# A change to a kernel

A Trainium2 kernel in raw Bass. Each change is traced through the code before it is run; then its result is given, and at the end why.

## The inputs

The reference program's inputs, by name, type and shape:

~~~text
x: float32 [4, 128, 64, 64]
L0_conv_Wq: float32 [128, 128]
L0_conv_bq: float32 [128]
L0_conv_Wk: float32 [128, 128]
L0_conv_bk: float32 [128]
L0_conv_Wv: float32 [128, 128]
L0_conv_bv: float32 [128]
L0_conv_Wo: float32 [128, 128]
L0_conv_bo: float32 [128]
L0_conv_gamma: float32 [128]
L0_conv_beta: float32 [128]
L1_conv_conv_spatial_w: float32 [128, 128, 3, 3]
L1_conv_conv_spatial_b: float32 [128]
L1_conv_conv_spectral_w: float32 [256, 256, 1, 1]
L1_conv_conv_spectral_b: float32 [256]
L1_conv_in_proj_w: float32 [512, 128]
L1_conv_conv1d_w: float32 [256, 1, 4]
L1_conv_conv1d_b: float32 [256]
L1_conv_x_proj_w: float32 [40, 256]
L1_conv_dt_proj_w: float32 [256, 8]
L1_conv_dt_proj_b: float32 [256]
L1_conv_A_log: float32 [256, 16]
L1_conv_D: float32 [256]
L1_conv_out_proj_w: float32 [128, 256]
~~~

## The kernel

This version passes the check below. Parts that the changes do not touch are left out, as marked.

~~~python
import numpy as np
import concourse.bass as bass
import concourse.mybir as mybir
from contextlib import ExitStack
F32, F32R = mybir.dt.float32, mybir.dt.float32r
ACT = mybir.ActivationFunctionType
ALU = mybir.AluOpType
AX = mybir.AxisListType
B, C, H, W = 4, 128, 64, 64
L = H * W
HEADS = 4
D = C // HEADS
SCALE = D ** -0.5
CH = 512
NCH = L // CH
NT = L // 128
PAIRS = NT // 2
QUADS = NT // 4
LN_EPS = 1e-5
LN_EXP = "natural_log_exp_and_others"
PARTS = 3 * D
SHIFT = PARTS + 2
def pipelined(e, n, depth, emit):
    lead = depth - 1 + (depth - 1) % 2
    for step in range(lead):
        emit(step, step % 2, [s for s in range(depth) if 0 <= step - s < n])
    with e.Fori(lead // 2, n // 2) as k:
        for r in range(2):
            emit(k * 2 + r, r, list(range(depth)))
    for step in range(n, n + depth - 1):
        emit(step, step % 2, [s for s in range(depth) if 0 <= step - s < n])
def clear(nc, sems):
    def part(e, n):
        for s in sems[n::4]:
            e.sem_clear(s)
    with nc.Block() as block:
        @block.vector
        def _(dve):
            part(dve, 0)
        @block.scalar
        def _(act):
            part(act, 1)
        @block.tensor
        def _(pe):
            part(pe, 2)
        @block.gpsimd
        def _(pool):
            part(pool, 3)
def layer0(nc, x, w, z_ext, nb=B):
    qk_split = nc.dram_tensor("qk_split", [2, 2, C, L], F32, kind="Internal").ap()
    with ExitStack() as ctx:
        def sb(name, shape, dt=F32):
            return ctx.enter_context(nc.sbuf_tensor(name, shape, dt))
        names = []
        def sem(name):
            s = ctx.enter_context(nc.semaphore(name))
            names.append(s)
            return s
        ps = ctx.enter_context(nc.psum_tensor("ps", [128, 8, CH], F32))
        w_sb = sb("w_sb", [C, 4, C])
# ... lines 61 to 80 left out
        def work(i):
            if i < 8:
                return exps[:, i // 2, CH * (i % 2):CH * (i % 2) + CH]
            i -= 8
            return split_buf[:, i // 4, i // 2 % 2, i % 2, :].bitcast(F32)
        loaded = sem("loaded")
        made = sem("made")
# ... lines 88 to 104 left out
            def _(pool):
                pool.memset(heads_out[:, 0, 0:W], 0.0).then_inc(zero_ready, 1)
                pool.memset(ones_d[:, :], 1.0)
                pool.memset(eps[:, :], LN_EPS)
                pool.memset(ones_c[:, :], 1.0 / C)
            @block.vector
            def _(dve):
                for buf in range(2):
                    nc.vector.memset(k_st[PARTS:128, buf, :].bitcast(F32), 1.0)
                dve.wait_ge(loaded, 16 * (12 + 2 * B))
                for r in range(0, 128, D):
                    nc.vector.tensor_copy(sel_o[r:r + D, :], id_sb[r:r + D, r:r + D])
# ... lines 117 to 123 left out
        def load_split(sp, head, i, c0, c1, done):
            for n, part in enumerate(((0, 1, 0), (0, 0, 1))[i]):
                sp.dma_start((q_st, k_st)[i][D * n:D * n + D, head % 2, c0 * CH:c1 * CH].bitcast(F32),
                             qk_split[i, part, D * head:D * head + D, c0 * CH:c1 * CH]).then_inc(done, 16)
        def project(b):
            with nc.Block() as block:
# ... lines 130 to 138 left out
                    def load(c, r):
                        sp.wait_ge(x_used, c + 1)
                        sp.dma_start(xc(r), x[b, :, bass.ts(c, CH)]).then_inc(x_in[r], 16)
                    def store(c, r):
                        sp.wait_ge(split_ready, c + 3)
                        for i in range(2):
                            for part in range(2):
                                sp.dma_start(qk_split[i, part, :, bass.ts(c, CH)], hilo(r, i, part).bitcast(F32)
                                             ).then_inc((st_even, st_odd)[r], 16)
# ... lines 148 to 162 left out
                def _(pe):
                    with pe.Fori(0, NCH // 4) as k:
                        for n in range(4):
# ... lines 166 to 169 left out
                            for i in range(2):
                                nc.tensor.matmul(ps[:, 3 * r + i, :], w_sb[:, i, :], xc(n),
                                                 start=True, stop=True).then_inc(q_proj, 1)
                            for j in range(CH // 128):
                                last = nc.tensor.matmul(ps[:, 3 * r + 2, 128 * j:128 * j + 128],
                                                        xc(n)[:, 128 * j:128 * j + 128], w_sb[:, 2, :],
                                                        start=True, stop=True)
                            last.then_inc(x_used, 1)
                @block.scalar
# ... lines 179 to 221 left out
        def attend(h, nxt):
            MAX_BANK, EXP_BANK, OUT_BANK, DEN_BANK = 0, 3, 6, 7
            buf, nbuf = (h or 0) % 2 if h is not None else None, nxt % 2 if nxt is not None else None
            def over_chunks(e, part, lead=None):
                if lead:
                    lead()
                with e.Fori(0, NCH // 2 - 1) as k:
                    for r in range(2):
                        part(k * 2 + r, r)
                for r in range(2):
                    part(NCH - 2 + r, r)
            def pair_sum(u):
                return split_buf[:, u // 4 % 2, u // 2 % 2, u % 2, :].bitcast(F32)
            def free_from(c, t):
                return c * NT + (t if t > 1 else t + 1)
            with nc.Block() as block:
                @block.sync
# ... lines 239 to 246 left out
                    def preload():
                        if h is not None:
                            sp.wait_ge(sexp_ready, NCH * NT)
                        for i in range(2):
                            load_split(sp, nxt + 1, i, 0, 1, first_loaded)
# ... lines 252 to 254 left out
                    def store_den(c):
                        sp.wait_ge(den_read, c + 2)
                        row = c * 16 + 4 * h
                        sp.dma_start(denom[row:row + 4, :], den_parts[::D, :]).then_inc(den_stored, 16)
# ... lines 259 to 275 left out
                def _(pe):
                    def max_tile(c, r, t):
                        if t and t % (CH // 128) == 0:
                            pe.wait_ge(q_piece[t // (CH // 128)], 48)
                        if t == 0 and r:
                            pe.wait_ge(k_rest, 48)
                        pe.wait_ge(smax_done, free_from(c, t))
                        nc.tensor.matmul(ps[:, MAX_BANK + t % 3, :], q_st[0:PARTS, nbuf, 128 * t:128 * t + 128],
                                         k_st[0:PARTS, nbuf, bass.ts(c, CH)], start=True, stop=True).then_inc(smax_ready, 1)
                    def exp_tile(c, t):
                        pe.wait_ge(exp_done, free_from(c, t))
                        nc.tensor.matmul(ps[:, EXP_BANK + t % 3, :], k_st[0:SHIFT, buf, 128 * t:128 * t + 128],
                                         q_st[0:SHIFT, buf, bass.ts(c, CH)], start=True, stop=True).then_inc(sexp_ready, 1)
                    def scores(c, r, v):
                        for t in range(4 * v, 4 * v + 4):
                            if nxt is not None:
                                max_tile(c, r, t)
                            if h is not None:
                                exp_tile(c, t)
                    def transpose_max():
                        pe.wait_ge(mneg_ready, 1)
                        nc.tensor.transpose(ps[0:NT, 0, 0:128], mneg[:, :], id_sb[:, :]).then_inc(mt_ready, 1)
# ... lines 298 to 317 left out
                    def part(c, r):
                        for v in range(QUADS):
                            if v + 1 < QUADS:
                                scores(c, r, v + 1)
                            elif not isinstance(c, int) or c + 1 < NCH:
                                scores(c + 1, 1 - r, 0)
                            if h is not None:
                                attn_v(c, r, v)
# ... lines 326 to 329 left out
                def _(act):
                    if h is None:
                        return
                    act.sem_inc(exp_done, 2)
                    act.sem_inc(out_read, 1)
                    def read_out(c):
                        act.wait_ge(av_done, c * PAIRS + PAIRS + 4)
                        nc.scalar.copy(heads_out[:, h, bass.ts(c, CH)], ps[:, OUT_BANK, :]).then_inc(out_read, 1)
                    def part(c, r):
                        for t in range(NT):
                            act.wait_ge(sexp_ready, c * NT + t + 1)
                            u, half = t // 2, t % 2
                            if half == 0:
                                act.wait_ge(av_done, c * PAIRS + u + 1)
                                act.wait_ge(summed, c * PAIRS + u + 5)
                            nc.scalar.activation(exps[:, u % 4, CH * half:CH * half + CH], ps[:, EXP_BANK + t % 3, :],
                                                 ACT.Exp, scale=SCALE).then_inc(exp_done, 1)
                            if t == 3 and (not isinstance(c, int) or c > 0):
                                read_out(c - 1)
# ... lines 349 to 355 left out
                def _(pool):
                    if h is None:
                        return
                    pool.sem_inc(av_done, 4)
                    pool.sem_inc(summed, 8)
                    pool.sem_inc(sum_used, 8)
                    with pool.Fori(0, NCH) as c:
                        for u in range(PAIRS):
                            pool.wait_ge(exp_done, c * NT + 2 * u + 4)
                            pool.wait_ge(sum_used, c * PAIRS + u + 1)
                            pool.tensor_tensor(pair_sum(u), exps[:, u % 4, 0:CH], exps[:, u % 4, CH:2 * CH], ALU.add).then_inc(summed, 1)
                @block.vector
                def _(dve):
# ... lines 369 to 372 left out
                    def read_den(c):
                        dve.wait_ge(sum_used, c * PAIRS + PAIRS + 8)
                        dve.wait_ge(den_stored, c * 16 + 16)
                        nc.vector.tensor_copy(den_parts[:, :], ps[:, DEN_BANK, :]).then_inc(den_read, 1)
                    def part(c, r):
                        for t in range(NT):
                            if nxt is not None:
                                dve.wait_ge(smax_ready, c * NT + t + 1)
                                nc.vector.tensor_reduce(mpart[:, c, t:t + 1], ps[:, MAX_BANK + t % 3, :], AX.X, ALU.max).then_inc(smax_done, 1)
                            if t == 3 and h is not None and (not isinstance(c, int) or c > 0):
                                read_den(c - 1)
# ... lines 384 to 388 left out
                    if nxt is not None:
                        dve.wait_ge(smax_done, NCH * NT + 2)
                        nc.vector.tensor_reduce(mneg[:, :], mpart[:, :, :].rearrange("p c t -> p t c"), AX.X, ALU.max,
                                                negate=True).then_inc(mneg_ready, 1)
                        dve.wait_ge(mt_ready, 1)
                        nc.vector.tensor_copy(mrow[:, 0, :], ps[0:NT, 0, 0:128]).then_inc(mrow_hi, 1)
# ... lines 395 to 399 left out
        def take_v():
            with nc.Block() as block:
                @block.vector
                def _(dve):
                    nc.vector.tensor_copy(v_cur[:, :, :, :], v_next[:, :, :, :])
# ... lines 405 to 410 left out
        def finish(b):
            X_IN, RECIP, NORMED, Y, CENTRED, SQUARE, RSTD = range(7)
            buf = lambda what, r: work(2 * what + r)
            Z, SCALED = range(2)
            with nc.Block() as block:
                @block.sync
                def _(sp):
                    sp.sem_inc(y_ready, 2)
                    with sp.Fori(0, NCH // 2) as k:
                        for r in range(2):
                            c = k * 2 + r
                            sp.wait_ge(y_ready, c + 1)
                            sp.dma_start(buf(X_IN, r), x[b, :, bass.ts(c, CH)]).then_inc((x_even, x_odd)[r], 16)
                    for i in range(2):
                        sp.wait_ge(z_ready, (NCH // 2, NCH)[i])
                        sp.dma_start(z_ext[b, :, W + i * L // 2:W + (i + 1) * L // 2], heads_out[:, Z, i * L // 2:(i + 1) * L // 2]
                                     ).then_inc(z_stored, 16)
                    sp.wait_ge(z_stored, 32)
                @block.tensor
                def _(pe):
                    for step in range(NCH + 3):
                        c = step
                        if c < NCH:
                            if c:
                                pe.wait_ge(log_d, c)
                            nc.tensor.matmul(ps[:, 1, :], sel_d[:, c, :], denom[:, :], start=True, stop=True).then_inc(d_ready, 1)
                            pe.wait_ge(normed, c + 2)
                            for h in range(HEADS):
                                ins = nc.tensor.matmul(ps[D * h:D * h + D, 0, :], sel_o[:, :],
                                                       heads_out[:, h, c * CH:c * CH + CH], start=True, stop=True)
                            ins.then_inc(o_ready, 1)
                        c, r = step - 1, (step - 1) % 2
                        if 0 <= c < NCH:
                            pe.wait_ge(normed, c + 3)
                            pe.wait_ge(y_ready, c + 1)
                            nc.tensor.matmul(ps[:, 2 + r, :], w_sb[:, 3, :], buf(NORMED, r), start=True, stop=True).then_inc(wo_ready, 1)
                        c, r = step - 2, step % 2
                        if 0 <= c < NCH:
                            pe.wait_ge(y_ready, c + 3)
                            pe.wait_ge(centred, c + 1)
                            nc.tensor.matmul(ps[:, 4 + r, :], ones_c[:, :], buf(Y, r), start=True, stop=True).then_inc(mean_ready, 1)
                        c, r = step - 3, (step - 3) % 2
                        if 0 <= c < NCH:
                            pe.wait_ge(squared, c + 1)
                            pe.wait_ge(rstd_ready, c + 1)
                            nc.tensor.matmul(ps[:, 6 + r, :], ones_c[:, :], buf(SQUARE, r), start=True, stop=True).then_inc(var_ready, 1)
                @block.scalar
                def _(act):
                    act.sem_inc(rstd_ready, 2)
                    nc.scalar.preload_act_table_set(LN_EXP)
                    def emit(step, par, stages):
                        if 0 in stages:
                            c, r = step, par
                            act.wait_ge(d_ready, c + 1)
                            act.wait_ge(normed, c + 1)
                            nc.scalar.activation(buf(RECIP, r), ps[:, 1, :], ACT.Ln).then_inc(log_d, 1)
                            act.wait_ge(log_d, c + 1)
                            nc.scalar.activation(buf(RECIP, r), buf(RECIP, r), ACT.Exp, scale=-1.0).then_inc(recip_d, 1)
                        if 2 in stages:
                            c, r = step - 2, par
                            act.wait_ge(centred, c + 3)
                            nc.scalar.activation(buf(SQUARE, r), buf(CENTRED, r), ACT.Square).then_inc(squared, 1)
                        if 3 in stages:
                            c, r = step - 3, (par - 3) % 2
                            act.wait_ge(var_ready, c + 1)
                            act.wait_ge(scaled, c + 1)
                            nc.scalar.activation(buf(RSTD, r), ps[:, 6 + r, :], ACT.Ln, bias=eps[:, 0:1]).then_inc(log_v, 1)
                            act.wait_ge(log_v, c + 1)
                            nc.scalar.activation(buf(RSTD, r), buf(RSTD, r), ACT.Exp, scale=-0.5).then_inc(rstd_ready, 1)
                        if 4 in stages:
                            c = step - 4
                            act.wait_ge(scaled, c + 3)
                            nc.scalar.activation(heads_out[:, Z, bass.ts(c, CH)], heads_out[:, SCALED, bass.ts(c, CH)], ACT.Identity,
                                                 bias=bias[:, 4:5], scale=bias[:, 3:4]).then_inc(z_ready, 1)
                    pipelined(act, NCH, 5, emit)
                @block.vector
                def _(dve):
# ... lines 488 to 490 left out
                    def emit(step, par, stages):
                        if 0 in stages:
                            c, r = step, par
                            dve.wait_ge(o_ready, c + 1)
                            dve.wait_ge(recip_d, c + 1)
                            nc.vector.tensor_tensor(buf(NORMED, r), ps[:, 0, :], buf(RECIP, r), ALU.mult).then_inc(normed, 1)
                        if 1 in stages:
                            c, r = step - 1, (par - 1) % 2
                            dve.wait_ge((x_even, x_odd)[r], (c - r) * 8 + 16)
                            dve.wait_ge(wo_ready, c + 1)
                            nc.vector.scalar_tensor_tensor(buf(Y, r), ps[:, 2 + r, :], bias[:, 2:3], buf(X_IN, r), ALU.add, ALU.add
                                                           ).then_inc(y_ready, 1)
                        if 2 in stages:
                            c, r = step - 2, par
                            dve.wait_ge(mean_ready, c + 1)
                            dve.wait_ge(scaled, c + 1)
                            nc.vector.tensor_tensor(buf(CENTRED, r), buf(Y, r), ps[:, 4 + r, :], ALU.subtract).then_inc(centred, 1)
                        if 3 in stages:
                            c, r = step - 3, (par - 3) % 2
                            dve.wait_ge(rstd_ready, c + 3)
                            nc.vector.tensor_tensor(heads_out[:, SCALED, bass.ts(c, CH)], buf(CENTRED, r), buf(RSTD, r), ALU.mult
                                                    ).then_inc(scaled, 1)
                    pipelined(dve, NCH, 4, emit)
            clear(nc, finish_sems)
        def batch(b, last):
            take_v()
            for h in range(HEADS):
                if h == HEADS - 1:
                    if not last:
                        project(b + 1)
                    attend(h, None if last else 0)
                else:
                    attend(h, h + 1)
            finish(b)
        project(0)
        attend(None, 0)
        if nb > 1:
            with nc.Fori(0, nb - 1) as b:
                batch(b, False)
        batch(nb - 1, True)
def denominators():
    m = np.zeros((128, NCH, HEADS, D), np.float32)
    for c in range(NCH):
        for h in range(HEADS):
            m[16 * c + 4 * h:16 * c + 4 * h + 4, c, h] = 1
    return m.reshape(128, NCH, 128)
ST = 16
GC = 128 // ST
INNER = 2 * C
LC = 512
STEPS = L // LC
ROWS = LC // W
HALO = (ROWS + 2) * W
GROUPS = INNER // GC
RANK = 8
def layer1(nc, z_ext, w, out, nb=B):
    NIT = nb * STEPS
    with ExitStack() as ctx:
        def sb(name, shape, dt=F32):
            return ctx.enter_context(nc.sbuf_tensor(name, shape, dt))
        names = []
        def sem(name):
            s = ctx.enter_context(nc.semaphore(name))
            names.append(s)
            return s
        ps = ctx.enter_context(nc.psum_tensor("ps1", [128, 8, CH], F32))
        DT_BANK, U_BANK, Y_BANK, O_BANK, ITEM_BANK = 0, 2, 4, 5, 6
        win = sb("win", [C, 2 * INNER])
        wtap = sb("wtap", [C, 4, INNER])
        wxd = sb("wxd", [128, 2, 128])
        wdt = sb("wdt", [128, INNER])
        sel_b = sb("sel_b", [128, 128])
        sel_c = sb("sel_c", [128, 128])
        sel_g = sb("sel_g", [128, 8, 128], F32R)
        sel_y = sb("sel_y", [128, 4, 32])
        wconv = sb("wconv", [C, 9, C])
        wspec = sb("wspec", [C, 4, C])
        wmix = sb("wmix", [C, 4, C])
        hilb = sb("hilb", [128, 128])
        wout = sb("wout", [128, 2, C])
        cols = sb("cols", [128, 9])
        a_neg = sb("a_neg", [128, GROUPS])
        carry = sb("carry", [128, STEPS + 1, GROUPS])
        row0 = sb("row0", [128, STEPS, W])
        hil0 = sb("hil0", [128, W])
        za = sb("za", [128, 2, HALO])
        zp = sb("zp", [128, 2, ROWS + 2, W + 2])
        zj = sb("zj", [128, 2, LC])
        xs = sb("xs", [128, 2, 2, LC])
        gz = sb("gz", [128, 2, 2, LC])
        s_dt = sb("s_dt", [128, 2, 4, LC], F32R)
        s_u = sb("s_u", [128, 2, 4, LC], F32R)
        b_rep = sb("b_rep", [128, 2, LC])
        c_rep = sb("c_rep", [128, 2, LC])
        g_t = sb("g_t", [128, 2, LC])
        o_sb = sb("o_sb", [128, 2, LC])
        stage_j = sb("stage_j", [128, ROWS, W])
        edt = sb("edt", [128, 2, LC])
        dt = sb("dt", [128, 2, LC])
        ux = sb("ux", [128, 2, LC])
        xd = sb("xd", [128, LC])
        yt = sb("yt", [128, 2, LC])
        NDA, NBU, NHH, NHC = 8, 4, 8, 8
        d_a = sb("d_a", [128, NDA, LC])
        b_u = sb("b_u", [128, NBU, LC])
        hh = sb("hh", [128, NHH, LC])
        hc = sb("hc", [128, NHC, LC])
        loaded, mixed, a_exp, carry_zero, row_zero, halved = [sem(n) for n in (
            "loaded1", "mixed", "a_exp", "carry_zero", "row_zero", "halved")]
        NLOAD = 15 * 16
        with nc.Block() as block:
            @block.sync
            def _(sp):
                for dst, src in (
                        (win[:, :], w["win"]), (xs[:, :, :, :].rearrange("p a b c -> p (a b c)")[:, 0:4 * INNER],
                                                w["taps"].rearrange("(o k) e -> o (k e)", o=1).to_broadcast([C, 4 * INNER])),
                        (wxd[:, :, :], w["wxd"]), (wdt[:, :], w["wdt"]), (sel_b[:, :], w["sel_b"]), (sel_c[:, :], w["sel_c"]),
                        (hh[:, 0:2, :].rearrange("p a b -> p (a b)"), w["sel_g"]), (sel_y[:, :, :], w["sel_y"]),
                        (wconv[:, :, :], w["wconv"]), (wspec[:, :, :], w["wspec"]), (hilb[:, :], w["hilb"]),
                        (hil0[:, :], w["hil0"].to_broadcast([128, W])), (wout[:, :, :], w["wout"]), (cols[:, :], w["cols"]),
                        (a_neg[:, :], w["a_log"])):
                    sp.dma_start(dst, src).then_inc(loaded, 16)
                sp.wait_ge(loaded, NLOAD)
            @block.gpsimd
            def _(pool):
                pool.memset(zp[:, :, :, :], 0.0)
                pool.memset(carry[:, :, :], 0.0)
                pool.memset(row0[:, :, :], 0.0).then_inc(row_zero, 1)
            @block.scalar
            def _(act):
                act.wait_ge(loaded, NLOAD)
                nc.scalar.activation(a_neg[:, :], a_neg[:, :], ACT.Exp).then_inc(a_exp, 1)
                act.wait_ge(a_exp, 1)
                nc.scalar.mul(a_neg[:, :], a_neg[:, :], -1.0)
            @block.vector
            def _(dve):
                dve.wait_ge(loaded, NLOAD)
                nc.vector.tensor_copy(sel_g[:, :, :].rearrange("p a b -> p (a b)"), hh[:, 0:2, :].rearrange("p a b -> p (a b)"))
                nc.vector.tensor_tensor(wtap[:, :, :],
                                        xs[:, :, :, :].rearrange("p a b c -> p (a b c)")[:, 0:4 * INNER].rearrange("p (k e) -> p k e", k=4),
                                        win[:, 0:INNER].rearrange("p (o e) -> p o e", o=1).to_broadcast([C, 4, INNER]), ALU.mult)
                RR, RI, IR, II = range(4)
                nc.vector.tensor_tensor(wmix[:, 0, :], wspec[:, RR, :], wspec[:, II, :], ALU.add)
                nc.vector.tensor_tensor(wmix[:, 1, :], wspec[:, RR, :], wspec[:, II, :], ALU.subtract)
                nc.vector.tensor_tensor(wmix[:, 2, :], wspec[:, IR, :], wspec[:, RI, :], ALU.subtract)
                nc.vector.tensor_tensor(wmix[:, 3, :], wspec[:, IR, :], wspec[:, RI, :], ALU.add).then_inc(mixed, 1)
                dve.wait_ge(mixed, 1)
                nc.vector.tensor_scalar_mul(wmix[:, :, :], wmix[:, :, :], 0.5).then_inc(halved, 1)
                dve.wait_ge(row_zero, 1)
                nc.vector.tensor_scalar(row0[:, 0, :], hil0[:, :], cols[:, 8:9], None, ALU.mult).then_inc(halved, 1)
                dve.wait_ge(halved, 2)
                nc.vector.tensor_tensor(wconv[:, 4, :], wconv[:, 4, :], wmix[:, 0, :], ALU.add)
                nc.vector.tensor_tensor(row0[:, 0, 0:1], row0[:, 0, 0:1], cols[:, 7:8], ALU.add)
        clear(nc, names)
        (z_in, flipped, item, item_read, sp_log, dt_sum, u_prod, hi_ready, lo_ready,
         dt_rep, u_rep, da_ready, bu_ready, scanned, kept, hc_ready, y_done, y_added, gated, z_used, o_ready, o_copied,
         o_full, o_even, o_odd) = [sem(x) for x in (
             "z_in", "flipped", "item", "item_read", "sp_log", "dt_sum", "u_prod",
             "hi_ready", "lo_ready", "dt_rep", "u_rep", "da_ready", "bu_ready", "scanned", "kept", "hc_ready", "y_done",
             "y_added", "gated", "z_used", "o_ready", "o_copied", "o_full", "o_even", "o_odd")]
        XS, XD, DT, BI, CI, GATE, GI, NITEM = 0, 2, 3, 5, 6, 7, 9, 10
        G = GROUPS
        LEAD = 4
        def ge(e, s, value):
            if not isinstance(value, int) or value > 0:
                e.wait_ge(s, value)
        def column(g):
            half, jj, i = g // 16, g // 4 % 4, g % 4
            return 2 * half + i // 2, jj + 4 * (i % 2)
        def steps(e, prepare, emit, tail):
            for g in range(G):
                prepare(0, 0, g)
            for it in range(2):
                emit(it, it)
            with e.Fori(1, NIT // 2) as k:
                for r in range(2):
                    emit(k * 2 + r, r)
            tail()
        with nc.Block() as block:
            @block.sync
            def _(sp):
                def load(j, p):
                    jw = j if isinstance(j, int) else j % NIT
                    b, lc = jw // STEPS, jw % STEPS
                    ge(sp, z_used, j - 1)
                    ge(sp, flipped, 2 * j)
                    sp.dma_start(za[:, p, :], z_ext[b, :, bass.ds(lc * LC, HALO)]).then_inc(z_in, 16)
                    sp.dma_start(zp[:, p, :, 1:W + 1], z_ext[b, :, bass.ds(lc * LC, HALO)].rearrange("c (h w) -> c h w", w=W)).then_inc(z_in, 16)
                    last = (STEPS - 1 - lc) * LC + W
                    sp.dma_start(stage_j[:, 0:ROWS - 1, :], z_ext[b, :, bass.ds(last + W, LC - W)].rearrange("c (h w) -> c h w", w=W)).then_inc(z_in, 16)
                    sp.dma_start(stage_j[:, ROWS - 1, :], z_ext[b, :, bass.ds((STEPS - lc) % STEPS * LC + W, W)]).then_inc(z_in, 16)
                def store(j, p):
                    b, lc = j // STEPS, j % STEPS
                    sp.wait_ge(o_full, j + 1)
                    sp.dma_start(out[b, :, bass.ds(lc * LC, LC)], o_sb[:, p, :]).then_inc((o_even, o_odd)[p], 16)
                load(0, 0)
                load(1, 1)
                load(2, 0)
                with sp.Fori(1, NIT // 2) as k:
                    store(k * 2 - 2, 0)
                    load(k * 2 + 1, 1)
                    store(k * 2 - 1, 1)
                    load(k * 2 + 2, 0)
                store(NIT - 2, 0)
                store(NIT - 1, 1)
                sp.wait_ge(o_even, 16 * (NIT // 2))
                sp.wait_ge(o_odd, 16 * (NIT // 2))
                sp.wait_ge(z_in, 64 * (NIT + 1))
            @block.tensor
            def _(pe):
                def bank(n):
                    return ps[:, ITEM_BANK + n % 2, :]
                def begin(j, n):
                    ge(pe, item_read, j * NITEM + n - 1)
                def prepare(j, p, g):
                    if 1 <= g <= 7:
                        if g == 1:
                            pe.wait_ge(z_in, j * 64 + 64)
                        for n in (g - 1,) if g < 7 else (6, 7):
                            h, k = n // 4, n % 4
                            if k == 0:
                                begin(j, XS + h)
                            ins = nc.tensor.matmul(bank(XS + h), wtap[:, k, 128 * h:128 * h + 128],
                                                   za[:, p, W - 3 + k:W - 3 + k + LC], start=(k == 0), stop=(k == 3))
                            if k == 3:
                                ins.then_inc(item, 1)
                    elif g in (11, 12):
                        i = g - 11
                        if i == 0:
                            begin(j, XD)
                            pe.wait_ge(item_read, j * NITEM + XS + 2)
                        ins = nc.tensor.matmul(bank(XD), wxd[:, i, :], xs[:, p, i, :], start=(i == 0), stop=(i == 1))
                        if i == 1:
                            ins.then_inc(item, 1)
                    elif g in (15, 16):
                        n = DT + g - 15
                        begin(j, n)
                        pe.wait_ge(item_read, j * NITEM + XD + 1)
                        nc.tensor.matmul(bank(n), wdt[:, 128 * (g - 15):128 * (g - 15) + 128], xd[:, :], start=True, stop=True
                                         ).then_inc(item, 1)
                    elif g in (19, 20):
                        n = BI + g - 19
                        begin(j, n)
                        nc.tensor.matmul(bank(n), (sel_b, sel_c)[g - 19][:, :], xd[:, :], start=True, stop=True).then_inc(item, 1)
                    elif g in (22, 23):
                        n, h = GATE + g - 22, g - 22
                        begin(j, n)
                        nc.tensor.matmul(bank(n), win[:, INNER + 128 * h:INNER + 128 * h + 128], za[:, p, W:W + LC],
                                         start=True, stop=True).then_inc(item, 1)
                    elif g == 29:
                        begin(j, GI)
                        pe.wait_ge(flipped, j * 2 + 2)
                        for i in range(LC // 128):
                            o = bank(GI)[:, 128 * i:128 * i + 128]
                            nc.tensor.matmul(o, za[:, p, W + 128 * i:W + 128 * i + 128], wmix[:, 2, :], start=True, stop=False)
                            ins = nc.tensor.matmul(o, zj[:, p, 128 * i:128 * i + 128], wmix[:, 3, :], start=False, stop=True)
                        ins.then_inc(item, 1)
                def fill(it, p, n):
                    o = ps[:, O_BANK, :]
                    if n < 9:
                        if n == 0:
                            ge(pe, o_copied, it)
                        dy, dx = n // 3, n % 3
                        nc.tensor.matmul(o.rearrange("p (a b) -> p a b", b=W), wconv[:, n, :], zp[:, p, dy:dy + ROWS, dx:dx + W],
                                         start=(n == 0), stop=False)
                    else:
                        nc.tensor.matmul(o, wmix[:, 1, :], zj[:, p, :], start=False, stop=False).then_inc(z_used, 1)
                def fill_g(it, p):
                    for i in range(LC // 128):
                        nc.tensor.matmul(ps[:, O_BANK, 128 * i:128 * i + 128], g_t[:, p, 128 * i:128 * i + 128], hilb[:, :],
                                         start=False, stop=False)
                def sum_states(it, n):
                    pe.wait_ge(hc_ready, it * G + 4 * n + 4)
                    if n % 4 == 0:
                        ge(pe, y_added, it * 2 + n // 4)
                    for i in range(4):
                        ins = nc.tensor.matmul(ps[32 * i:32 * i + 32, Y_BANK, :], sel_y[:, n % 4, :], hc[:, (4 * n + i) % NHC, :],
                                               start=(n % 4 == 0), stop=(n % 4 == 3))
                    ins.then_inc(y_done, 1)
                def out_proj(it, i):
                    if i == 0:
                        pe.wait_ge(gated, it * 2 + 2)
                    ins = nc.tensor.matmul(ps[:, O_BANK, :], wout[:, i, :], yt[:, i, :], start=False, stop=(i == 1))
                    if i == 1:
                        ins.then_inc(o_ready, 1)
                def repeat_dt(it, p, g):
                    s, j = column(g)
                    if g == 0:
                        pe.wait_ge(lo_ready, it * 4 + 2)
                    ge(pe, da_ready, it * G + g - 1)
                    nc.tensor.matmul(ps[:, DT_BANK + g % 2, :], sel_g[:, j, :], s_dt[:, p, s, :], start=True, stop=True).then_inc(dt_rep, 1)
                def repeat_u(it, p, g):
                    s, j = column(g)
                    if g == 0:
                        pe.wait_ge(lo_ready, it * 4 + 4)
                    ge(pe, bu_ready, it * G + g - 1)
                    nc.tensor.matmul(ps[:, U_BANK + g % 2, :], sel_g[:, j, :], s_u[:, p, s, :], start=True, stop=True).then_inc(u_rep, 1)
                FILLS = (18, 21, 21, 24, 24, 25, 26, 27, 27, 28)
                def emit(it, p):
                    for g in range(G):
                        if isinstance(it, int) and it == g == 0:
                            for d in range(LEAD):
                                repeat_dt(it, p, d)
                        repeat_u(it, p, g)
                        prepare(it + 1, 1 - p, g)
                        if g in (0, 4) and not (isinstance(it, int) and it == 0):
                            sum_states(it - 1, 6 + g // 4)
                        if g in (13, 14) and not (isinstance(it, int) and it == 0):
                            out_proj(it - 1, g - 13)
                        for n in range(10):
                            if FILLS[n] == g:
                                fill(it, p, n)
                        if g == 30:
                            fill_g(it, p)
                        if g >= 8 and g % 4 == 0:
                            sum_states(it, g // 4 - 2)
                        if g + LEAD < G:
                            repeat_dt(it, p, g + LEAD)
                        else:
                            repeat_dt(it + 1, 1 - p, g + LEAD - G)
                def tail():
                    sum_states(NIT - 1, 6)
                    sum_states(NIT - 1, 7)
                    for i in range(2):
                        out_proj(NIT - 1, i)
                steps(pe, prepare, emit, tail)
            @block.scalar
            def _(act):
                def take(j, n):
                    act.wait_ge(item, j * NITEM + n + 1)
                    return ps[:, ITEM_BANK + n % 2, :]
                def silus(dst, j, n, bias):
                    for h in range(2):
                        nc.scalar.activation(dst[:, h, :], take(j, n + h), ACT.Silu, bias=bias(h)).then_inc(item_read, 1)
                    nc.scalar.preload_act_table_set(LN_EXP)
                def high(j, p, stack, src, part):
                    a = slice(64 * part, 64 * part + 64)
                    nc.scalar.copy(stack[a, p, part::2, :], src[a, :, :]).then_inc(hi_ready, 1)
                def prepare(j, p, g):
                    if g == 3:
                        act.wait_ge(z_in, j * 64 + 64)
                        zf = zj[:, p, :].rearrange("p (h w) -> p h w", w=W)
                        nc.scalar.copy(zf[:, :, 0:1], stage_j[:, ::-1, 0:1]).then_inc(flipped, 1)
                        nc.scalar.copy(zf[:, :, 1:W], stage_j[:, ::-1, W - 1:0:-1]).then_inc(flipped, 1)
                    elif g == 10:
                        ge(act, y_added, j * 2 - 2)
                        silus(xs[:, p, :, :], j, XS, lambda h: cols[:, h:h + 1])
                    elif g == 15:
                        nc.scalar.copy(xd[:, :], take(j, XD)).then_inc(item_read, 1)
                    elif g in (19, 20):
                        h = g - 19
                        if h == 0:
                            ge(act, lo_ready, j * 4)
                        nc.scalar.activation(dt[:, h, :], take(j, DT + h), ACT.Relu, bias=cols[:, 2 + h:3 + h])
                        nc.scalar.activation(edt[:, h, :], take(j, DT + h), ACT.Abs, bias=cols[:, 2 + h:3 + h]).then_inc(item_read, 1)
                    elif g == 21:
                        act.wait_ge(item_read, j * NITEM + DT + 2)
                        nc.scalar.activation(edt[:, :, :], edt[:, :, :], ACT.Exp, scale=-1.0).then_inc(sp_log, 1)
                    elif g == 22:
                        act.wait_ge(sp_log, j * 2 + 1)
                        nc.scalar.activation(edt[:, :, :], edt[:, :, :], ACT.Ln, bias=1.0).then_inc(sp_log, 1)
                    elif g in (23, 24):
                        nc.scalar.copy((b_rep, c_rep)[g - 23][:, p, :], take(j, BI + g - 23)).then_inc(item_read, 1)
                    elif g in (25, 26):
                        act.wait_ge(dt_sum, j + 1)
                        high(j, p, s_dt, dt, g - 25)
                    elif g in (27, 28):
                        act.wait_ge(u_prod, j + 1)
                        high(j, p, s_u, ux, g - 27)
                    elif g == 29:
                        ge(act, gated, j * 2 - 2)
                        silus(gz[:, p, :, :], j, GATE, lambda h: 0.0)
                    elif g == 31:
                        nc.scalar.copy(g_t[:, p, :], take(j, GI)).then_inc(item_read, 1)
                KEEP = 6
                def last_state(it, p, g):
                    act.wait_ge(scanned, it * G + g + 1)
                    s, j = column(g)
                    nc.scalar.copy(carry[:, it % STEPS + 1, s * 8 + j:s * 8 + j + 1],
                                   hh[:, g % NHH, LC - 1:LC]).then_inc(kept, 1)
                def decay(it, g):
                    s, j = column(g)
                    act.wait_ge(dt_rep, it * G + g + 1)
                    ge(act, scanned, it * G + g - NDA + 1)
                    nc.scalar.activation(d_a[:, g % NDA, :], ps[:, DT_BANK + g % 2, :], ACT.Exp,
                                         scale=a_neg[:, s * 8 + j:s * 8 + j + 1]).then_inc(da_ready, 1)
                def emit(it, p):
                    for g in range(G):
                        decay(it, g)
                        if g >= KEEP:
                            last_state(it, p, g - KEEP)
                        elif not (isinstance(it, int) and it == 0):
                            last_state(it - 1, 1 - p, G + g - KEEP)
                        prepare(it + 1, 1 - p, g)
                        if g == 17 and not (isinstance(it, int) and it == 0):
                            output(it - 1, 1 - p)
                def output(it, p):
                    act.wait_ge(o_ready, it + 1)
                    if not (isinstance(it, int) and it < 2):
                        act.wait_ge((o_even, o_odd)[p], (it - p) * 8)
                    nc.scalar.activation(o_sb[:, p, :], ps[:, O_BANK, :], ACT.Identity, bias=cols[:, 6:7]).then_inc(o_copied, 1)
                def tail():
                    for g in range(LEAD - 2):
                        decay(NIT, g)
                    for g in range(G - KEEP, G):
                        last_state(NIT - 1, 1, g)
                    output(NIT - 1, 1)
                nc.scalar.preload_act_table_set(LN_EXP)
                steps(act, prepare, emit, tail)
            @block.vector
            def _(dve):
                def low(j, p, stack, src, part, n):
                    a, b = slice(64 * part, 64 * part + 64), slice(64 - 64 * part, 128 - 64 * part)
                    dve.wait_ge(hi_ready, j * 4 + 2 * n + part + 1)
                    nc.vector.tensor_tensor(stack[b, p, part::2, :], src[a, :, :], stack[a, p, part::2, :].bitcast(F32), ALU.subtract
                                            ).then_inc(lo_ready, 1)
                def prepare(j, p, g):
                    if g == 20:
                        dve.wait_ge(sp_log, j * 2 + 2)
                        nc.vector.tensor_tensor(dt[:, :, :], dt[:, :, :], edt[:, :, :], ALU.add).then_inc(dt_sum, 1)
                    elif g == 21:
                        dve.wait_ge(dt_sum, j + 1)
                        nc.vector.tensor_tensor(ux[:, :, :], dt[:, :, :], xs[:, p, :, :], ALU.mult).then_inc(u_prod, 1)
                    elif g in (25, 26):
                        low(j, p, s_dt, dt, g - 25, 0)
                    elif g in (27, 28):
                        low(j, p, s_u, ux, g - 27, 1)
                def add_skip(it, p, half):
                    dve.wait_ge(y_done, it * 8 + 4 * half + 4)
                    ge(dve, o_ready, it)
                    nc.vector.scalar_tensor_tensor(yt[:, half, :], xs[:, p, half, :], cols[:, 4 + half:5 + half], ps[:, Y_BANK, :],
                                                   ALU.mult, ALU.add).then_inc(y_added, 1)
                def add_row(it, p):
                    dve.wait_ge(o_copied, it + 1)
                    nc.vector.tensor_tensor(o_sb[:, p, 0:W], o_sb[:, p, 0:W], row0[:, it % STEPS, :], ALU.add).then_inc(o_full, 1)
                def times_b(it, p, g):
                    dve.wait_ge(u_rep, it * G + g + 1)
                    if g == 0:
                        dve.wait_ge(item_read, it * NITEM + BI + 1)
                    ge(dve, scanned, it * G + g - NBU + 1)
                    nc.vector.tensor_tensor(b_u[:, g % NBU, :], ps[:, U_BANK + g % 2, :], b_rep[:, p, :], ALU.mult).then_inc(bu_ready, 1)
                def emit(it, p):
                    times_b(it, p, 0)
                    for g in range(G):
                        if g + 1 < G:
                            times_b(it, p, g + 1)
                        s, j = column(g)
                        dve.wait_ge(bu_ready, it * G + g + 1)
                        dve.wait_ge(da_ready, it * G + g + 1)
                        ge(dve, hc_ready, it * G + g - NHH + 1)
                        ge(dve, kept, it * G + g - NHH + 1)
                        nc.vector.tensor_tensor_scan(hh[:, g % NHH, :], d_a[:, g % NDA, :], b_u[:, g % NBU, :],
                                                     carry[:, it % STEPS, s * 8 + j:s * 8 + j + 1], ALU.mult, ALU.add).then_inc(scanned, 1)
                        prepare(it + 1, 1 - p, g)
                        if g == 21:
                            add_skip(it, p, 0)
                        if not (isinstance(it, int) and it == 0):
                            if g == 5:
                                add_skip(it - 1, 1 - p, 1)
                            if g == 16:
                                add_row(it - 1, 1 - p)
                def tail():
                    add_skip(NIT - 1, 1, 1)
                    add_row(NIT - 1, 1)
                steps(dve, prepare, emit, tail)
            @block.gpsimd
            def _(pool):
                def gate(it, p, half):
                    pool.wait_ge(y_added, it * 2 + half + 1)
                    pool.tensor_tensor(yt[:, half, :], yt[:, half, :], gz[:, p, half, :], ALU.mult).then_inc(gated, 1)
                def emit(it, p):
                    for g in range(G):
                        pool.wait_ge(scanned, it * G + g + 1)
                        if g == 0:
                            pool.wait_ge(item_read, it * NITEM + CI + 1)
                        ge(pool, y_done, it * 8 + (g - NHC) // 4 + 1)
                        pool.tensor_tensor(hc[:, g % NHC, :], hh[:, g % NHH, :], c_rep[:, p, :], ALU.mult).then_inc(hc_ready, 1)
                        if g == 22:
                            gate(it, p, 0)
                        if g == 6 and not (isinstance(it, int) and it == 0):
                            gate(it - 1, 1 - p, 1)
                def tail():
                    gate(NIT - 1, 1, 1)
                steps(pool, lambda j, p, g: None, emit, tail)
        clear(nc, names)
def hilbert():
    s = np.zeros(W)
    s[1:W // 2], s[W // 2 + 1:] = 1, -1
    return np.real(np.fft.ifft(1j * s[:, None] * np.fft.fft(np.eye(W), axis=0), axis=0))
def host(i):
    f = np.float32
    c = np.ascontiguousarray
    w = {}
    w["win"] = c(i["L1_conv_in_proj_w"].T)
    w["taps"] = c(i["L1_conv_conv1d_w"][:, 0, :].T)
    xp = i["L1_conv_x_proj_w"]
# ... lines 987 to 998 left out
    for j in range(8):
        for h in range(2):
            m[64 * h + 8 * j + p // ST, j, p] = 1
    w["sel_g"] = m.reshape(128, 1024)
    m = np.zeros((128, 4, 32), f)
    for j in range(4):
# ... lines 1005 to 1016 left out
    w["a_log"] = c(i["L1_conv_A_log"].reshape(GROUPS, 128).T)
    return w
def build(nc, x, l0, w, out):
    z_ext = nc.dram_tensor("z_ext", [B, C, L + 2 * W], F32, kind="Internal").ap()
    layer0(nc, x, l0, z_ext)
    layer1(nc, z_ext, w, out)
def kernel(**inputs):
# ... lines 1024 to 1034 left out
    aps = {n: nc.dram_tensor(n, v.shape, mybir.dt.from_np(v.dtype), kind="ExternalInput").ap() for n, v in arrays.items()}
    out = nc.dram_tensor("out", (B, C, L), F32, kind="ExternalOutput").ap()
    build(nc, aps["in_x"], {n: aps["in_" + n] for n in l0}, {n: aps["in_" + n] for n in w}, out)
    r = run_bass_kernel_spmd(nc, [arrays], core_ids=[0])
    return r.results[0]["out"].reshape(B, C, H, W)
~~~

## The check

Each version is built for the chip and then run in the instruction-level simulator with its race detector on. The run must end, and the outputs must be finite and agree with the reference within bounds. A version can fail by a data race, a semaphore race, a deadlock, NaN or inf, wrong values, a read of memory that it has not written, or a refusal by the build. The simulator fills memory that was never written with NaN and refuses most reads of bytes that still belong to an earlier tile. The race detector takes semaphore waits and drains, with what follows from them, as order. Queue order serves between TensorE's matmuls and transposes, except in the row-tile case below; on another engine it does not order a compute instruction's write after an earlier compute instruction's read, whatever the distance. It also counts as data races, when nothing orders them, two engines on one PSUM bank and 32-partition quadrant, reads included; two matmuls from different row tiles of one tiling mode into one bank and quadrant; and two Pool instructions in which different Q7 cores both read or both write the same 16 partitions, the cores being counted from each operand's start partition. A wait on an engine's compute instruction covers its earlier compute instructions. Most reads of SBUF or PSUM bytes last written under another tensor's name are refused, padding included.

## Change 1, to the kernel above

~~~diff
--- before.py
+++ after.py
@@ -554,7 +554,8 @@
             names.append(s)
             return s
         ps = ctx.enter_context(nc.psum_tensor("ps1", [128, 8, CH], F32))
-        DT_BANK, U_BANK, Y_BANK, O_BANK, ITEM_BANK = 0, 2, 4, 5, 6
+        DT_BANK, U_BANK, Y_BANK, O_BANK, ITEM_BANK = 0, 3, 4, 5, 6
+        ND = 3
         win = sb("win", [C, 2 * INNER])
         wtap = sb("wtap", [C, 4, INNER])
         wxd = sb("wxd", [128, 2, 128])
@@ -590,8 +591,7 @@
         ux = sb("ux", [128, 2, LC])
         xd = sb("xd", [128, LC])
         yt = sb("yt", [128, 2, LC])
-        NDA, NBU, NHH, NHC = 8, 4, 8, 8
-        d_a = sb("d_a", [128, NDA, LC])
+        NBU, NHH, NHC = 4, 8, 8
         b_u = sb("b_u", [128, NBU, LC])
         hh = sb("hh", [128, NHH, LC])
         hc = sb("hc", [128, NHC, LC])
@@ -650,13 +650,16 @@
              "y_added", "gated", "z_used", "o_ready", "o_copied", "o_full", "o_even", "o_odd")]
         XS, XD, DT, BI, CI, GATE, GI, NITEM = 0, 2, 3, 5, 6, 7, 9, 10
         G = GROUPS
-        LEAD = 4
+        LEAD = 2
         def ge(e, s, value):
             if not isinstance(value, int) or value > 0:
                 e.wait_ge(s, value)
         def column(g):
             half, jj, i = g // 16, g // 4 % 4, g % 4
             return 2 * half + i // 2, jj + 4 * (i % 2)
+        def decay_bank_free(it, g):
+            before = g - ND if g >= ND else max(k for k in range(G) if k % ND == g % ND) - G
+            return it * G + before + 1
         def steps(e, prepare, emit, tail):
             for g in range(G):
                 prepare(0, 0, g)
@@ -777,21 +780,25 @@
                     s, j = column(g)
                     if g == 0:
                         pe.wait_ge(lo_ready, it * 4 + 2)
-                    ge(pe, da_ready, it * G + g - 1)
-                    nc.tensor.matmul(ps[:, DT_BANK + g % 2, :], sel_g[:, j, :], s_dt[:, p, s, :], start=True, stop=True).then_inc(dt_rep, 1)
+                    ge(pe, scanned, decay_bank_free(it, g))
+                    nc.tensor.matmul(ps[:, DT_BANK + g % ND, :], sel_g[:, j, :], s_dt[:, p, s, :], start=True, stop=True).then_inc(dt_rep, 1)
                 def repeat_u(it, p, g):
                     s, j = column(g)
                     if g == 0:
                         pe.wait_ge(lo_ready, it * 4 + 4)
-                    ge(pe, bu_ready, it * G + g - 1)
-                    nc.tensor.matmul(ps[:, U_BANK + g % 2, :], sel_g[:, j, :], s_u[:, p, s, :], start=True, stop=True).then_inc(u_rep, 1)
+                    ge(pe, bu_ready, it * G + g)
+                    nc.tensor.matmul(ps[:, U_BANK, :], sel_g[:, j, :], s_u[:, p, s, :], start=True, stop=True).then_inc(u_rep, 1)
                 FILLS = (18, 21, 21, 24, 24, 25, 26, 27, 27, 28)
                 def emit(it, p):
                     for g in range(G):
                         if isinstance(it, int) and it == g == 0:
                             for d in range(LEAD):
                                 repeat_dt(it, p, d)
-                        repeat_u(it, p, g)
+                            repeat_u(it, p, 0)
+                        if g + 1 < G:
+                            repeat_u(it, p, g + 1)
+                        else:
+                            repeat_u(it + 1, 1 - p, 0)
                         prepare(it + 1, 1 - p, g)
                         if g in (0, 4) and not (isinstance(it, int) and it == 0):
                             sum_states(it - 1, 6 + g // 4)
@@ -871,8 +878,8 @@
                 def decay(it, g):
                     s, j = column(g)
                     act.wait_ge(dt_rep, it * G + g + 1)
-                    ge(act, scanned, it * G + g - NDA + 1)
-                    nc.scalar.activation(d_a[:, g % NDA, :], ps[:, DT_BANK + g % 2, :], ACT.Exp,
+                    da = ps[:, DT_BANK + g % ND, :]
+                    nc.scalar.activation(da, da, ACT.Exp,
                                          scale=a_neg[:, s * 8 + j:s * 8 + j + 1]).then_inc(da_ready, 1)
                 def emit(it, p):
                     for g in range(G):
@@ -928,7 +935,7 @@
                     if g == 0:
                         dve.wait_ge(item_read, it * NITEM + BI + 1)
                     ge(dve, scanned, it * G + g - NBU + 1)
-                    nc.vector.tensor_tensor(b_u[:, g % NBU, :], ps[:, U_BANK + g % 2, :], b_rep[:, p, :], ALU.mult).then_inc(bu_ready, 1)
+                    nc.vector.tensor_tensor(b_u[:, g % NBU, :], ps[:, U_BANK, :], b_rep[:, p, :], ALU.mult).then_inc(bu_ready, 1)
                 def emit(it, p):
                     times_b(it, p, 0)
                     for g in range(G):
@@ -939,7 +946,7 @@
                         dve.wait_ge(da_ready, it * G + g + 1)
                         ge(dve, hc_ready, it * G + g - NHH + 1)
                         ge(dve, kept, it * G + g - NHH + 1)
-                        nc.vector.tensor_tensor_scan(hh[:, g % NHH, :], d_a[:, g % NDA, :], b_u[:, g % NBU, :],
+                        nc.vector.tensor_tensor_scan(hh[:, g % NHH, :], ps[:, DT_BANK + g % ND, :], b_u[:, g % NBU, :],
                                                      carry[:, it % STEPS, s * 8 + j:s * 8 + j + 1], ALU.mult, ALU.add).then_inc(scanned, 1)
                         prepare(it + 1, 1 - p, g)
                         if g == 21:
~~~

### Trace

**Step 1. Hunks in order.**
- Bank names: DT 0, U 3 (was 2), and ND = 3, so decay banks are 0, 1, 2. Y, O and ITEM keep 4, 5, 6/7.
- SBUF: `d_a` and `NDA` are removed.
- `LEAD` goes 4 to 2, and `decay_bank_free` is new.
- PE: `repeat_dt` waits on `scanned` instead of `da_ready`. `repeat_u` uses one bank and waits `bu_ready >= it*G+g`, and it is issued one group ahead.
- ACT: `decay` runs in place on the PSUM bank and loses its `scanned` wait.
- DVE: `times_b` reads bank 3, and the scan reads the decay from PSUM.

**Step 2. Operand rules.** `nc.scalar.activation(da, da, ACT.Exp, ...)` reads and writes fp32 PSUM, and the Trainium skill's PSUM page allows ScalarE 4-byte writes there. The scan has `ps[...]` and `b_u` as tensor inputs, so one is from PSUM; the page's limit for a VectorE instruction is one. `carry` is a pointer scalar, and all operands start at partition 0. Each matmul output is 512 fp32, one bank. `times_b` has one PSUM input. SBUF use shrinks by 16 KiB per partition. `d_a` and `NDA` have no printed use left.

**Step 3. Is `decay_bank_free` right at the wrap?** G = 32. For g=0 the candidates are 0,3..30, so before = -2 and the value is it\*32-1, which is scan 30 of the previous step. For g=1, before = 31-32 = -1, value it\*32, scan 31. For g=2, before = 29-32 = -3, value it\*32-2, scan 29. Banks: 30%3=0, 31%3=1, 29%3=2. All match. For g=3: value it\*32+1, scan 0, bank 0. For g=17: it\*32+15, scan 14, bank 2. For g=31: it\*32+29, scan 28, bank 1. At it=0, g=0..2 give -1, 0, -2, and `ge` skips them for banks not yet used in this block.

**Step 4. Bank order for decay.** Bank 0 at g=0: PE matmul, `dt_rep` 1, ACT exp, `da_ready` 1, DVE scan 0, `scanned` 1. PE's `repeat_dt(0,0,3)` waits `scanned >= 1`. Each handover PE→ACT→DVE→PE is a wait. Could ACT overwrite a bank still being scanned now that its own `scanned` wait is gone? `decay(3)` waits `dt_rep >= 4`, raised only after PE passed `scanned >= 1`. The matmul has `start=True`, so accumulate bits left by earlier use do not matter. While DVE scans g, ACT may be in (g+1)%3 and PE in (g+2)%3, all different.

**Step 5. Single U bank.** `repeat_u(it,g)` waits `bu_ready >= it*32+g`, meaning `times_b(g-1)` has finished reading bank 3. Values: g=1 at it=0 waits 1; g=17 waits 17; `repeat_u(1,1,0)` waits 32. `times_b(g)` waits `u_rep >= it*32+g+1`. For g=0 at it=0 the extra call before `repeat_u(0,0,1)` supplies it; later steps get it from g=31 of the step before. No group is issued twice or missed.

**Step 6. Are the stacks ready and safe?** `repeat_u(it+1,1-p,0)` at PE g=31 waits `lo_ready >= (it+1)*4+4`, produced by DVE at g=28. `repeat_dt(it+1,1-p,0)` at g=30 waits +2, from DVE g=26. In the other direction, ACT rewrites `s_u` buffer 1-p at g=27; its last reader is `repeat_u(it-1,..,31)`, issued at PE g=30 of it-1. ACT has passed `dt_rep >= it*32+28`, which covers it. `s_dt` at g=25 is covered likewise by `dt_rep >= it*32+26`.

**Step 7. Deadlock in the basic ring.** At the end of group g, PE waits for scan g-1. DVE issues `times_b(g)` before scan g-1, which needs `repeat_u(g)`, issued at PE group g-1. Decay g-1 needs `repeat_dt(g-1)`, issued at PE group g-3. The ring advances.

**Step 8. Cross waits that a shorter LEAD might close into a cycle.**
- PE g=22, `begin(j, 7)` needs item_read j\*10+6, BI read at ACT g=23, after `decay(23)`. `repeat_dt(23)` went out at PE g=21. Open by exactly one place, which suffices.
- PE g=23 needs the CI read at ACT g=24; `repeat_dt(24)` went out at PE g=22.
- PE g=19 and 20 need ACT g=19 and 20; those repeats went out at 17 and 18.
- PE g=29 needs the first gate read at ACT g=29; `repeat_dt(29)` went out at 27.
- DVE after scan 20 waits `sp_log` from ACT g=22. `decay(22)` needs `repeat_dt(22)` at PE g=20, which waits scan 19, already done. Before it, PE g=20 needs the DT read at ACT g=20, and `sum_states(it,3)` needs `hc_ready` it\*32+16; both are reachable.
- DVE after scan 16 waits `o_copied` from ACT g=17. `repeat_dt(17)` at PE g=15 waits scan 14, and `out_proj` at PE g=14 is earlier.
- DVE after scan 5 waits `y_done` from PE g=4, before which `repeat_dt(5)` waits only scan 2.
- DVE after scan 25 waits `hi_ready` from ACT g=25; `repeat_dt(25)` at PE g=23 waits scan 22.

None of these closes a cycle.

**Step 9. Removed waits and what they carried.** ACT's `scanned` wait also ordered other writes. `b_rep` at ACT g=23 overwrites the buffer last read by `times_b(it-1,31)`; `last_state(it,17)` has just waited `scanned >= it*32+18`, which covers it. `c_rep` at g=24 was last read by Pool at it-1; `last_state(it,18)` waits scan 18, which had waited `hc_ready >= it*32+11`. PE's `da_ready` wait could have covered `g_t` for `fill_g`. `begin(it+1, 1)` waits item_read (it+1)\*10, which includes that copy. `repeat_u` being earlier weakens what `u_rep` tells DVE. DVE's writes to `yt` rest on `o_ready`, and its `s_u` writes at g=27, 28 follow `hi_ready` from ACT, so neither leans on `u_rep`.

**Step 10. Tail.** `range(LEAD - 2)` is empty. PE still issues `repeat_dt(NIT,0)` and `(NIT,1)`, waiting `scanned` NIT\*32-1 and NIT\*32, both reached by scans 30 and 31 of the last step. Scan 31 needs `kept` from ACT g=29 and `hc_ready` 24 of that step; the latter needs `y_done` from PE g=20. `repeat_u(NIT,0,0)` waits `bu_ready` NIT\*32 and `lo_ready` NIT\*4+4; `prepare(NIT)` runs on ACT and DVE, since `load` reaches index NIT. Nobody reads those banks. `clear` sits in a later block and its body is printed; the semaphores have one incrementing engine each here.

**Step 11. Weighing.** Values are the same fp32 exponentials in another memory. The riskiest access is the in-place exp in a bank shared by three engines; `ge(pe, scanned, decay_bank_free(it, g))` with the `dt_rep` and `da_ready` waits closes it. The tightest progress point is PE g=22 against ACT g=23, and it holds. The forecast is that the version passes.

Verdict before the run: it passes the check (chance of passing: 90 in 100).

### Result

The version passed the check. It also gave the right result on a Trainium2 chip.

## Why change 1 passed

A near version deadlocked:

~~~text
DeadlockException: Deadlock detected!
simulate(): machine quiescent with 23 timeline(s) still parked — deadlock:
  core 0 I-23172: parked on SemWait { wait: SyncWait { sync_type: semaphore, id: 178, ant_name: Some("scanned"), wait_mode: sem_ge_imm, wait_value: Some(31), wait_reg: None }, receive_overhead_ns: 29 }
  core 0 I-24323: parked on SemWait { wait: SyncWait { sync_type: semaphore, id: 174, ant_name: Some("dt_rep"), wait_mode: sem_ge_imm, wait_value: Some(33), wait_reg: None }, receive_overhead_ns: 8 }
[cut]
~~~

From that version to this one:

~~~diff
--- before.py
+++ after.py
@@ -795,5 +795,9 @@
                             for d in range(LEAD):
                                 repeat_dt(it, p, d)
-                        repeat_u(it, p, g)
+                            repeat_u(it, p, 0)
+                        if g + 1 < G:
+                            repeat_u(it, p, g + 1)
+                        else:
+                            repeat_u(it + 1, 1 - p, 0)
                         prepare(it + 1, 1 - p, g)
                         if g in (0, 4) and not (isinstance(it, int) and it == 0):
~~~

The tight place is the wrap of 32 groups over three banks. Inside a step, `repeat_dt(g + 2)` waits for scan g-1. At g = 30 it becomes `repeat_dt(it + 1, 1 - p, 0)`, whose bank 0 was last used by group 30. `decay_bank_free` gives (it+1)\*32-1, so scan 30 itself must finish. DVE issues `times_b(it, p, g + 1)` before scan g, so scan 30 stands behind `times_b` 31, which needs `repeat_u` 31. `repeat_u(it, p, g + 1)` at g = 30 puts that matmul ahead of the wait. At g = 31 the wait is for scan 31, with no later `times_b` before it.

The near version issued `repeat_u(it, p, g)`, so group 31's came at g = 31, behind the wait at g = 30. Its message fits the first wrap. `scanned` at 31 equals `decay_bank_free(1, 0)`, likely the parked PE matmul. `dt_rep` at 33 is the wait of decay 0 of step 1, likely ACT. DVE's park on `u_rep` 32 lies in the cut part and follows from the code.

The deciding rule comes from the code: each engine's issue order plus its waits must form no cycle. The original kernel's `repeat_dt` waited on `da_ready`, which does not depend on that scan directly.

The trace in hindsight. No step decided it fully. Step 3 computed the wrap values correctly, but step 7 did not carry them into the ring.
Step 7, false: "At the end of group g, PE waits for scan g-1". At g = 30 the wait is for scan 30 and at g = 31 for scan 31. Scan 30 needs `repeat_u` 31, issued at PE g = 30 just before that wait.
Step 4, false at the wrap: "all different". Groups 31, next 0 and next 1 use banks 1, 0 and 1; only the wait for scan 31 separates the first and last.
Step 11, false: "The tightest progress point is PE g=22 against ACT g=23". It is g = 30 against `times_b` 31.
The pass settles the doubt about progress; the chip run gave the right result too.

To carry over. When a bank ring's length does not divide the group count and its refill waits for a consumer's completion, recompute the wait at the wrap, then check that everything the consumer's engine issues before that instruction has its input issued ahead of the wait.
